# Rebalancing the shared-expert steps before and after the routed loop, and the schedule of the final token combines

A Trainium2 kernel in raw Bass, reviewed for correctness before it was run.

## The reference

~~~python
import numpy as np
import jax
import jax.numpy as jnp
def _softmax(x, axis=-1):
    return jax.nn.softmax(x, axis=axis)
def _gelu(x):
    return jax.nn.gelu(x, approximate=True)
def _silu(x):
    return jax.nn.silu(x)
def _sigmoid(x):
    return jax.nn.sigmoid(x)
def _layernorm(x, axis=-1, eps=1e-05):
    m = jnp.mean(x, axis=axis, keepdims=True)
    v = jnp.var(x, axis=axis, keepdims=True)
    return (x - m) / jnp.sqrt(v + eps)
def _scatter_add(tgt, idx, src, axis=0):
    return tgt.at[idx].add(src)
def _segment_sum(src, seg, n):
    return jax.ops.segment_sum(src, seg, n)
kernel_name = 'mk_flamingo_gated_d1_seqx_r4_3920bf'
def setup_inputs(seed: int=0):
    np.random.seed(seed)
    _w = jnp.asarray
    def _rec_inputs():
        import jax
        import jax.numpy as jnp
        _rk = jax.random.key(seed)
        x = 7.22e-05 + 1 * jax.random.normal(jax.random.fold_in(_rk, 1), (8, 100, 512), jnp.float32)
        _lenS = 100 - jax.random.randint(jax.random.fold_in(_rk, 7), (8,), 0, max(1, 100 // 4) + 1, jnp.int32)
        _lenS2 = 361 - jax.random.randint(jax.random.fold_in(_rk, 8), (8,), 0, max(1, 361 // 4) + 1, jnp.int32)
        _ctx_2048P = jax.random.normal(jax.random.fold_in(_rk, 11), (8, 16, 512), jnp.float32)
        _ctx_2048c = jax.random.dirichlet(jax.random.fold_in(_rk, 511), 0.3 * jnp.ones((16,), jnp.float32), (8, 361))
        _ctx_2048t = jnp.einsum('bsk,bkd->bsd', _ctx_2048c, _ctx_2048P)
        _ctx_2048t = _ctx_2048t * jax.lax.rsqrt(jnp.mean(jnp.square(_ctx_2048t)) + 1e-12) * 0.953939
        ctx_2048 = -0.000514642 + 1.00011 * (_ctx_2048t + 0.3 * jax.random.normal(jax.random.fold_in(_rk, 611), (8, 361, 512), jnp.float32))
        _g = jax.random.normal(jax.random.fold_in(_rk, 9001), (2, 1), jnp.float32)
        _g = jnp.sign(_g) * jnp.maximum(jnp.abs(_g), 1.0) + (_g == 0) * 1.0
        g_xattn = _g[0]
        g_ffn = _g[1]
        return (x, ctx_2048, g_xattn, g_ffn)
    x, ctx_2048, g_xattn, g_ffn = _rec_inputs()
    def _L0_xattn_setup():
        import jax, jax.numpy as jnp
        import numpy as np
        D_MODEL = 512
        NUM_HEADS = 16
        HEAD_DIM = D_MODEL // NUM_HEADS
        def _fq_sym(x, axis):
            s = jnp.max(jnp.abs(x), axis=axis, keepdims=True) / 127.0
            s = jnp.maximum(s, 1e-08)
            q = jnp.clip(jnp.round(x / s), -127.0, 127.0) * s
            return x + jax.lax.stop_gradient(q - x)
        def _fq_unsigned(x, axis):
            s = jnp.max(x, axis=axis, keepdims=True) / 255.0
            s = jnp.maximum(s, 1e-08)
            q = jnp.clip(jnp.round(x / s), 0.0, 255.0) * s
            return x + jax.lax.stop_gradient(q - x)
        key = jax.random.key(seed)
        ks = jax.random.split(key, 8)
        B, N, M, C = (2, 512, 128, D_MODEL)
        return {'x': jax.random.normal(ks[0], (B, N, C), jnp.float32), 'cond': jax.random.normal(ks[1], (B, M, C), jnp.float32), 'Wq': jax.random.normal(ks[2], (C, C), jnp.float32) * 0.02, 'bq': jnp.zeros((C,), jnp.float32), 'Wkv': jax.random.normal(ks[3], (C, 2 * C), jnp.float32) * 0.02, 'bkv': jnp.zeros((2 * C,), jnp.float32), 'Wp': jax.random.normal(ks[4], (C, C), jnp.float32) * 0.02, 'bp': jnp.zeros((C,), jnp.float32)}
    _L0_xattn_all = _L0_xattn_setup()
    _L0_xattn_in = {k: v for k, v in _L0_xattn_all.items() if k in ('Wq', 'bq', 'Wkv', 'bkv', 'Wp', 'bp')}
    del _L0_xattn_all
    def _L0_ffn_setup():
        import jax, jax.numpy as jnp
        import numpy as np
        DIM = 512
        INTER = 352
        E = 16
        TOPK = 4
        G = 4
        TOPK_G = 2
        N_SHARED = 2
        SHARED_INTER = N_SHARED * INTER
        ROUTE_SCALE = 1.0
        def _moe_forward(x, Wg, W1, W3, W2, Ws1, Ws3, Ws2):
            B, S, D = x.shape
            xt = x.reshape(-1, D)
            T = xt.shape[0]
            scores = jax.nn.softmax(xt @ Wg.T, axis=-1)
            sg = scores.reshape(T, G, E // G)
            group_scores = sg.max(axis=-1)
            gidx = jax.lax.top_k(group_scores, TOPK_G)[1]
            gmask = jax.nn.one_hot(gidx, G, dtype=jnp.float32).sum(axis=1) > 0
            masked = jnp.where(gmask[:, :, None], sg, -jnp.inf).reshape(T, E)
            topi = jax.lax.top_k(masked, TOPK)[1]
            weights = jnp.take_along_axis(scores, topi, axis=1) * ROUTE_SCALE
            combine = jnp.zeros((T, E), xt.dtype).at[jnp.arange(T)[:, None], topi].add(weights)
            h = jax.nn.silu(jnp.einsum('td,eid->eti', xt, W1)) * jnp.einsum('td,eid->eti', xt, W3)
            expert_out = jnp.einsum('eti,edi->etd', h, W2)
            y = jnp.einsum('etd,te->td', expert_out, combine)
            z = jax.nn.silu(xt @ Ws1.T) * (xt @ Ws3.T) @ Ws2.T
            return (y + z).reshape(B, S, D)
        key = jax.random.key(seed)
        ks = jax.random.split(key, 8)
        s = 0.02
        x = jax.random.normal(ks[0], (1, 512, DIM), dtype=jnp.float32)
        Wg = jax.random.normal(ks[1], (E, DIM), dtype=jnp.float32) * s
        W1 = jax.random.normal(ks[2], (E, INTER, DIM), dtype=jnp.float32) * s
        W3 = jax.random.normal(ks[3], (E, INTER, DIM), dtype=jnp.float32) * s
        W2 = jax.random.normal(ks[4], (E, DIM, INTER), dtype=jnp.float32) * s
        Ws1 = jax.random.normal(ks[5], (SHARED_INTER, DIM), dtype=jnp.float32) * s
        Ws3 = jax.random.normal(ks[6], (SHARED_INTER, DIM), dtype=jnp.float32) * s
        Ws2 = jax.random.normal(ks[7], (DIM, SHARED_INTER), dtype=jnp.float32) * s
        return {'x': x, 'Wg': Wg, 'W1': W1, 'W3': W3, 'W2': W2, 'Ws1': Ws1, 'Ws3': Ws3, 'Ws2': Ws2}
    _L0_ffn_all = _L0_ffn_setup()
    _L0_ffn_in = {k: v for k, v in _L0_ffn_all.items() if k in ('Wg', 'W1', 'W3', 'W2', 'Ws1', 'Ws3', 'Ws2')}
    del _L0_ffn_all
    return {'x': x, 'ctx_2048': ctx_2048, 'g_xattn': g_xattn, 'g_ffn': g_ffn, 'L0_xattn_Wq': _L0_xattn_in['Wq'], 'L0_xattn_bq': _L0_xattn_in['bq'], 'L0_xattn_Wkv': _L0_xattn_in['Wkv'], 'L0_xattn_bkv': _L0_xattn_in['bkv'], 'L0_xattn_Wp': _L0_xattn_in['Wp'], 'L0_xattn_bp': _L0_xattn_in['bp'], 'L0_ffn_Wg': _L0_ffn_in['Wg'], 'L0_ffn_W1': _L0_ffn_in['W1'], 'L0_ffn_W3': _L0_ffn_in['W3'], 'L0_ffn_W2': _L0_ffn_in['W2'], 'L0_ffn_Ws1': _L0_ffn_in['Ws1'], 'L0_ffn_Ws3': _L0_ffn_in['Ws3'], 'L0_ffn_Ws2': _L0_ffn_in['Ws2']}
def reference(x, ctx_2048, g_xattn, g_ffn, L0_xattn_Wq, L0_xattn_bq, L0_xattn_Wkv, L0_xattn_bkv, L0_xattn_Wp, L0_xattn_bp, L0_ffn_Wg, L0_ffn_W1, L0_ffn_W3, L0_ffn_W2, L0_ffn_Ws1, L0_ffn_Ws3, L0_ffn_Ws2):
    import jax
    import jax.numpy as jnp
    def _L0_xattn_ref(x, cond, Wq, bq, Wkv, bkv, Wp, bp):
        import jax, jax.numpy as jnp
        import numpy as np
        D_MODEL = 512
        NUM_HEADS = 16
        HEAD_DIM = D_MODEL // NUM_HEADS
        def _fq_sym(x, axis):
            s = jnp.max(jnp.abs(x), axis=axis, keepdims=True) / 127.0
            s = jnp.maximum(s, 1e-08)
            q = jnp.clip(jnp.round(x / s), -127.0, 127.0) * s
            return x + jax.lax.stop_gradient(q - x)
        def _fq_unsigned(x, axis):
            s = jnp.max(x, axis=axis, keepdims=True) / 255.0
            s = jnp.maximum(s, 1e-08)
            q = jnp.clip(jnp.round(x / s), 0.0, 255.0) * s
            return x + jax.lax.stop_gradient(q - x)
        B, N, C = x.shape
        H, hd = (NUM_HEADS, HEAD_DIM)
        q = (x @ Wq + bq).reshape(1, B * N, H, hd)
        kv = (cond @ Wkv + bkv).reshape(1, -1, 2, H, hd)
        k, v = (kv[:, :, 0], kv[:, :, 1])
        scale = 1.0 / np.sqrt(hd).astype(np.float32)
        q = jnp.transpose(q * scale, (0, 2, 1, 3))
        k = jnp.transpose(k, (0, 2, 1, 3))
        v = jnp.transpose(v, (0, 2, 1, 3))
        q = _fq_sym(q, axis=-1)
        k = _fq_sym(k, axis=-1)
        v = _fq_sym(v, axis=2)
        attn = jnp.einsum('bhqd,bhkd->bhqk', q, k)
        attn = jax.nn.softmax(attn.astype(jnp.float32), axis=-1)
        attn = _fq_unsigned(attn, axis=-1)
        out = jnp.einsum('bhqk,bhkd->bhqd', attn, v)
        out = jnp.transpose(out, (0, 2, 1, 3)).reshape(B, N, C)
        return out @ Wp + bp
    def _L0_ffn_ref(x, Wg, W1, W3, W2, Ws1, Ws3, Ws2):
        import jax, jax.numpy as jnp
        import numpy as np
        DIM = 512
        INTER = 352
        E = 16
        TOPK = 4
        G = 4
        TOPK_G = 2
        N_SHARED = 2
        SHARED_INTER = N_SHARED * INTER
        ROUTE_SCALE = 1.0
        def _moe_forward(x, Wg, W1, W3, W2, Ws1, Ws3, Ws2):
            B, S, D = x.shape
            xt = x.reshape(-1, D)
            T = xt.shape[0]
            scores = jax.nn.softmax(xt @ Wg.T, axis=-1)
            sg = scores.reshape(T, G, E // G)
            group_scores = sg.max(axis=-1)
            gidx = jax.lax.top_k(group_scores, TOPK_G)[1]
            gmask = jax.nn.one_hot(gidx, G, dtype=jnp.float32).sum(axis=1) > 0
            masked = jnp.where(gmask[:, :, None], sg, -jnp.inf).reshape(T, E)
            topi = jax.lax.top_k(masked, TOPK)[1]
            weights = jnp.take_along_axis(scores, topi, axis=1) * ROUTE_SCALE
            combine = jnp.zeros((T, E), xt.dtype).at[jnp.arange(T)[:, None], topi].add(weights)
            h = jax.nn.silu(jnp.einsum('td,eid->eti', xt, W1)) * jnp.einsum('td,eid->eti', xt, W3)
            expert_out = jnp.einsum('eti,edi->etd', h, W2)
            y = jnp.einsum('etd,te->td', expert_out, combine)
            z = jax.nn.silu(xt @ Ws1.T) * (xt @ Ws3.T) @ Ws2.T
            return (y + z).reshape(B, S, D)
        return _moe_forward(x, Wg, W1, W3, W2, Ws1, Ws3, Ws2)
    x = x + jnp.tanh(g_xattn[0]) * _L0_xattn_ref(_layernorm(x, axis=-1), ctx_2048, L0_xattn_Wq, L0_xattn_bq, L0_xattn_Wkv, L0_xattn_bkv, L0_xattn_Wp, L0_xattn_bp)
    x = x + jnp.tanh(g_ffn[0]) * _L0_ffn_ref(_layernorm(x, axis=-1), L0_ffn_Wg, L0_ffn_W1, L0_ffn_W3, L0_ffn_W2, L0_ffn_Ws1, L0_ffn_Ws3, L0_ffn_Ws2)
    return x
_drawn_inputs = setup_inputs
def setup_inputs(seed=0):
    import zlib
    import numpy as np
    out = dict(_drawn_inputs(seed))
    spreads = {'L0_xattn_bq': (0.0, 2.0), 'L0_xattn_bkv': (0.0, 0.1), 'L0_xattn_bp': (0.0, 0.1)}
    factors = {'L0_xattn_Wq': 8.0,
     'L0_ffn_Wg': 7.315,
     'L0_ffn_W1': 6.132,
     'L0_ffn_W3': 6.106,
     'L0_ffn_W2': 6.09,
     'L0_ffn_Ws1': 8.0,
     'L0_ffn_Ws3': 8.0,
     'L0_ffn_Ws2': 8.0}
    for name, (base, spread) in spreads.items():
        noise = np.random.default_rng([zlib.crc32(name.encode()), seed]).standard_normal(out[name].shape)
        drawn = base * np.exp(spread * noise) if base else spread * noise
        out[name] = jnp.asarray(drawn.astype(out[name].dtype))
    for name, factor in factors.items():
        out[name] = (out[name] * factor).astype(out[name].dtype)
    return out
~~~

## The kernel before

This version passed the check below.

Parts that the change does not touch are left out, as marked.

~~~python
import math
from contextlib import ExitStack
import concourse.bass as bass
from concourse import mybir
def gated_xattn_moe_kernel(
    nc: bass.Bass,
    x: bass.AP,
    ctx_t: bass.AP,
    g_xattn: bass.AP,
    g_ffn: bass.AP,
    wq: bass.AP,
    bq: bass.AP,
    wkv: bass.AP,
    bkv: bass.AP,
    wp: bass.AP,
    bp: bass.AP,
    wg_t: bass.AP,
    w_up: bass.AP,
    w_down: bass.AP,
    out: bass.AP,
):
    f32, bf16, i16 = mybir.dt.float32, mybir.dt.bfloat16, mybir.dt.int16
    ALU, ACT, AX = mybir.AluOpType, mybir.ActivationFunctionType, mybir.AxisListType
    P = 128
    NTOK, D = x.shape
    DC = D // P
    NKEY = ctx_t.shape[2]
    H, HD = 16, 32
    HG = P // HD
    NG = H // HG
    T = (NTOK + P - 1) // P
    TAIL = NTOK - (T - 1) * P
    KT = (NKEY + P - 1) // P
    KPAD = KT * P
    E = wg_t.shape[2]
    EX = w_up.shape[0]
    INTER = w_up.shape[2] // (2 * DC)
    IC = w_down.shape[2] // D
    IW = [min(P, INTER - P * c) for c in range(IC)]
    EG, TOPG, TOPK = 4, 2, 4
    SHARED = EX - E
    MAXT = (NTOK * TOPK - E) // P + E + 1
    MINT = NTOK * TOPK // P
    SU = SHARED * T
    PRE = 10
    POST = SU - PRE
    COMBINED = [[], [0], [1, 2], [3, 4], [5, 6]]
    POS_STEP = 3
    POS, TOT = T * E, 2 * T * E
    LN_EPS = 1e-5
    QSCALE = 1.0 / math.sqrt(HD)
    LOG255 = math.log(255.0)
    BANK = 512
    BANK_SPANS = lambda banks: [(a * BANK, min(b * BANK, NKEY) - a * BANK) for a, b in zip(banks, banks[1:])]
    MAX_SPANS, MAX_BANK = BANK_SPANS([0, 2, 3, 5, 6]), [0, 2]
    EXP_SPANS, EXP_BANK = BANK_SPANS([0, 2, 4, 6]), [3, 5]
    NM, NE, OUT_BANK = len(MAX_SPANS), len(EXP_SPANS), 7
    ctx = ExitStack()
    with ctx:
        def sb(name, shape, dt):
            return ctx.enter_context(nc.sbuf_tensor(name, shape, dt))
        def sem(name):
            return ctx.enter_context(nc.semaphore(name))
        key_parts = nc.dram_tensor("key_parts", [KPAD, H * P], bf16, kind="Internal").ap()
        expert_in = nc.dram_tensor("expert_in", [(MAXT + 1) * P, D], f32, kind="Internal").ap()
        expert_out = nc.dram_tensor("expert_out", [(MAXT + 1) * P, D], f32, kind="Internal").ap()
        ZEROED = [(expert_in, a) for a in range(MAXT + 1)]
        ZEROED += [(expert_out, a) for a in range(MINT, MAXT + 1)]
        arena_a = sb("arena_a", [P, DC * KPAD], f32)
        arena_b = sb("arena_b", [P, 4608], f32)
        x_sb = sb("x_sb", [P, T, D], f32)
        w_qkv = sb("w_qkv", [P, 3, DC, D], f32)
        bias_rows = sb("bias_rows", [P, 3, D], f32)
        bv_col = sb("bv_col", [P, NG], f32)
        xt = sb("xt", [P, T * D], f32)
        q_t = sb("q_t", [P, H, T * P], bf16)
        v_q = sb("v_q", [P, KT, D], bf16)
        proj_f = sb("proj_f", [P, 2, D], f32)
        proj_i = sb("proj_i", [P, 2, D], i16)
        proj_d = sb("proj_d", [P, 2, D], f32)
        proj_r = sb("proj_r", [P, 2, D], f32)
        parts = sb("parts", [P, 2, H, HG, HD], bf16)
        ident = sb("ident", [P, P], f32)
        gates = sb("gates", [P, 2], f32)
        wg_sb = sb("wg_sb", [P, DC, E], f32)
        stats = sb("stats", [P, T, 6], f32)
        mean_var = sb("mean_var", [P, T, 2], f32)
        std = sb("std", [P, T], f32)
        amax = sb("amax", [P, 2, H], f32)
        step = sb("step", [P, 2, H], f32)
        inv_step = sb("inv_step", [P, 2, H], f32)
        v_amax = sb("v_amax", [P, NG], f32)
        v_part = sb("v_part", [P, (NKEY + BANK - 1) // BANK], f32)
        v_step = sb("v_step", [P, NG], f32)
        v_inv = sb("v_inv", [P, NG], f32)
        q_step = sb("q_step", [P, H, T], f32)
        tail_step = sb("tail_step", [P, NG], f32)
        neg_tail_step = sb("neg_tail_step", [P, NG], f32)
        tail_sums = sb("tail_sums", [P, NG, NE], f32)
        tail_inv = sb("tail_inv", [P, NG], f32)
        neg_q_step = sb("neg_q_step", [P, H, T], f32)
        span_max = sb("span_max", [P, 2, NM], f32)
        row_max = sb("row_max", [P, 2], f32)
        exp_bias = sb("exp_bias", [P, 2], f32)
        exp_sums = sb("exp_sums", [P, H, T, NE], f32)
        inv_sum = sb("inv_sum", [P, H, T], f32)
        logit = sb("logit", [P, T, E], f32)
        score = sb("score", [P, T, E], f32)
        tok = sb("tok", [P, T], f32)
        grp = sb("grp", [P, T, EG], f32)
        grp_rank = sb("grp_rank", [P, T, EG], f32)
        rank = sb("rank", [P, T, E], f32)
        sel = sb("sel", [P, T, E], f32)
        sel_before = sb("sel_before", [P, T, E], f32)
        sel_total = sb("sel_total", [P, E], f32)
        slot_of = sb("slot_of", [P, T, E], f32)
        slot_j = sb("slot_j", [P, TOPK, T], f32)
        slot_i = sb("slot_i", [P, TOPK, T], mybir.dt.int32)
        weight_j = sb("weight_j", [P, TOPK, T], f32)
        valid = sb("valid", [P, 1], f32)
        count = sb("count", [P, E], f32)
        thresholds = sb("thresholds", [P, T - 1], f32)
        tiles_of = sb("tiles_of", [P, E], f32)
        first_tile = sb("first_tile", [P, E], f32)
        end_tile = sb("end_tile", [P, E], f32)
        tile_no = sb("tile_no", [P, MAXT], f32)
        tile_expert = sb("tile_expert", [P, MAXT], f32)
        tile_tmp = sb("tile_tmp", [P, MAXT], f32)
        n_pairs = sb("n_pairs", [P, 2], mybir.dt.int32)
        weight_col = sb("weight_col", [P, MAXT], mybir.dt.int32)
        weight_need = sb("weight_need", [P, MAXT], mybir.dt.int32)
        end_step = sb("end_step", [P, E], mybir.dt.int32)
        iota_i = sb("iota_i", [P, MAXT], mybir.dt.int32)
        upper = sb("upper", [P, P], f32)
        ones = sb("ones", [P, P], f32)
        before = sb("before", [P, E, E], f32)
        before_g = sb("before_g", [P, EG, EG], f32)
        ps = ctx.enter_context(nc.psum_tensor("ps", [P, 8, BANK], f32))
        ps_flat = ps[:, :, :].rearrange("p b n -> p (b n)")
        ctx_sb = arena_a[:, :].rearrange("p (k n) -> p k n", k=DC)
        def bf_view(a, cols):
            return arena_a[:, a:a + cols // 2].bitcast(bf16)
        half = KPAD // 2
        k_t = [w_qkv[:, 1 + i, :, :].rearrange("p k n -> p (k n)").bitcast(bf16)[:, 0:KPAD] for i in range(2)]
        k_t[1:1] = [bf_view(half * i, KPAD) for i in range(2)]
        k_t += [arena_b[:, half * i:half * (i + 1)].bitcast(bf16) for i in range(2)]
        NK = len(k_t)
        attn_tail = bias_rows[:, 0, 0:NG * HD].rearrange("p (g d) -> p g d", g=NG)
        p_int = [arena_a[:, half * (2 + i):half * (3 + i)].bitcast(i16) for i in range(2)]
        p_bf = [bf_view(half * (4 + i), KPAD) for i in range(2)]
        p_t = [bf_view(half * (6 + i), KPAD).rearrange("p (c q) -> p c q", q=P) for i in range(2)]
        UPC, DNC = 2 * DC * INTER, IC * D
        SLOT = UPC + DNC
        x_rows = xt[:, 0:2 * D].rearrange("p (b d) -> p b d", b=2)
        xe_t = xt[:, 2 * D:4 * D].rearrange("p (b k q) -> p b k q", b=2, k=DC)
        y_rows = xt[:, 4 * D:6 * D].rearrange("p (b d) -> p b d", b=2)
        xn = arena_b[:, 0:T * D].rearrange("p (t d) -> p t d", t=T)
        v_f = arena_b[:, 0:KPAD]
        v_i = arena_b[:, KPAD:KPAD + half].bitcast(i16)
        v_b = arena_b[:, KPAD:KPAD + half].bitcast(bf16)
        v_fs = [v_f, xt[:, 0:KPAD]]
        x_t = xt[:, :].rearrange("p (k q) -> p k q", k=DC)
        attn = xt[:, :].rearrange("p (t d) -> p t d", t=T)
        q_f32 = q_t[:, :, :].rearrange("p h q -> p (h q)").bitcast(f32)
        attn_t = q_f32[:, 0:DC * T * P].rearrange("p (k q) -> p k q", k=DC)
        x2_t = q_f32[:, DC * T * P:2 * DC * T * P].rearrange("p (k q) -> p k q", k=DC)
        y_sb = v_q[:, :, :].rearrange("p c d -> p (c d)").bitcast(f32)[:, 0:T * D].rearrange("p (t d) -> p t d", t=T)
        wp_sb = w_qkv[:, 0, :, :]
        h_act = proj_f
        h_mul = proj_d
        h_t = proj_r
        v_q32 = v_q[:, :, :].rearrange("p c d -> p (c d)").bitcast(f32)
        rank_tmp = arena_a[:, 2 * SLOT:2 * SLOT + T * E * E].rearrange("p (t e f) -> p t e f", t=T, e=E)
        rank_eq = v_q32[:, T * D:T * D + T * E * E].rearrange("p (t e f) -> p t e f", t=T, e=E)
        part_words = parts[:, :, :, :, :].rearrange("p b h g d -> p (b h g d)").bitcast(f32)
        past = part_words[:, 0:MAXT * E].rearrange("p (s e) -> p s e", e=E)
        prefix = part_words[:, MAXT * E:(MAXT + E) * E].rearrange("p (e f) -> p e f", f=E)
        over = part_words[:, (MAXT + E) * E:(MAXT + E + T - 1) * E].rearrange("p (e t) -> p e t", e=E)
        pick = part_words[:, (MAXT + E + T - 1) * E:(MAXT + E + 2 * T - 1) * E].rearrange("p (t e) -> p t e", e=E)
        NGATHER = 8
        gathered = arena_b[:, 0:NGATHER * D].rearrange("p (b d) -> p b d", b=NGATHER)
        s_x = [sem(f"x_in_{t}") for t in range(T)]
        s_wq, s_wk, s_wv, s_wp, s_small = map(sem, ["wq_in", "wk_in", "wv_in", "wp_in", "small_in"])
        s_ctx = sem("ctx_in")
        s_pad = sem("pads_zeroed")
        s_ident = sem("ident_ready")
        s_var = sem("variance_ready")
        s_std = sem("std_ready")
        s_xn = sem("normed_ready")
        s_tr = sem("transposes_done")
        s_xt = sem("transposed_copied")
        s_proj = sem("projection_done")
        s_pf = sem("projection_read")
        s_kd = sem("dequantised_ready")
        s_hi = sem("high_part_ready")
        s_rest = sem("rest_ready")
        s_mid = sem("middle_part_ready")
        s_parts = sem("low_part_ready")
        s_qi = sem("query_integers_ready")
        s_qt = [sem("query_transposed_0"), sem("query_transposed_1")]
        s_kp = [sem("key_parts_stored_0"), sem("key_parts_stored_1")]
        s_vps = sem("value_product_done")
        s_vf = sem("values_copied")
        s_vi = sem("value_integers_made")
        s_vb = sem("value_integers_ready")
        s_vq = sem("values_transposed")
        s_buf = sem("attention_pads_zeroed")
        s_kt = [sem(f"keys_in_{i}") for i in range(NK)]
        s_tail = sem("tail_steps_in")
        s_tout = sem("tail_outputs_in")
        s_tnorm = sem("tail_outputs_normalised")
        s_qa = sem("scores_for_max_done")
        s_qb = sem("scores_for_exp_done")
        s_max = sem("span_maximum_done")
        s_row = sem("row_maximum_done")
        s_bias = sem("exp_bias_ready")
        s_exp = sem("exp_done")
        s_conv = sem("probabilities_ready")
        s_pt = [sem("probabilities_transposed_0"), sem("probabilities_transposed_1")]
        s_av = sem("head_output_done")
        s_ao = sem("head_output_copied")
        s_attn = sem("attention_normalised")
        s_otr = sem("attention_transposes_done")
        s_ot = sem("attention_transposed_copied")
        s_out = sem("out_projection_done")
        s_x1 = sem("residual_ready")
        s_gate = sem("gate_values_ready")
        s_lg = sem("logits_done")
        s_lgc = sem("logits_centred")
        s_sc = sem("score_exps_done")
        s_sel = sem("selection_ready")
        s_pos = sem("positions_done")
        s_rows = sem("token_rows_ready")
        s_slots = sem("slots_ready")
        s_zero = sem("zeros_ready")
        s_xz = sem("expert_in_zeroed")
        s_scat = [sem(f"tokens_scattered_{j}") for j in range(TOPK)]
        s_win = [sem("weights_in_0"), sem("weights_in_1")]
        s_wready = sem("expert_weights_ready")
        s_xr = [sem("expert_rows_in_0"), sem("expert_rows_in_1")]
        s_xtr = sem("expert_rows_transposes_done")
        s_xec = sem("expert_rows_transposed_copied")
        s_h = sem("up_products_done")
        s_silu = sem("silu_done")
        s_hm = sem("hidden_ready")
        s_htr = sem("hidden_transposes_done")
        s_ht = sem("hidden_transposed_copied")
# ... lines 248 to 261 left out
        NV = (NKEY + BANK - 1) // BANK
        NP = T + KT
        def spread(a, shape):
            return a.unsqueeze(2).to_broadcast(shape)
        GT = HG * (T - 1) + 1
        NTILE = NG * GT
# ... lines 268 to 272 left out
        def _(sp):
# ... lines 274 to 352 left out
            for n in range(2, EX + 1):
                weights_ready(n - 1)
                if n - 2 < SHARED:
                    sp.wait_ge(s_y, min(T * (n - 1), PRE))
                else:
                    if n - 2 == SHARED:
                        sp.wait_ge(s_slots, 1)
                    e = n - 2 - SHARED
                    sp.wait_ge(s_y, sp.value_load(end_step[0:1, e:e + 1], min_val=1, max_val=PRE + MAXT))
                    sp.sem_inc(s_sp, 1)
                load_weights(n)
# ... lines 364 to 370 left out
        def _(pe):
# ... lines 372 to 522 left out
            def shared(u, number, t, column_of, column_before):
# ... lines 524 to 531 left out
                if u:
                    down(number - 1, column_before, 1 - q)
            for u in range(PRE):
                part, t = divmod(u, T)
                if u == POS_STEP:
# ... lines 537 to 545 left out
            def routed(s, q, col, need, col_before, look_up):
                u = PRE + s
                src = lambda k: xe_t[:, q, k, :]
                pe.wait_ge(s_wready, need)
# ... lines 550 to 558 left out
            def pair(b, first):
                s0, s1 = b * 2, b * 2 + 1
                before = ((PRE - 1) // T % 2) * SLOT if first else column(s0 - 1)
                c0, need0 = column(s0), needed(s0)
                c1, need1 = routed(s0, 0, c0, need0, before, lambda: (column(s1), needed(s1)))
# ... lines 564 to 571 left out
            for k in range(POST):
                shared(PRE + k, pairs * 2 + PRE + k, T - POST + k, (EX % 2) * SLOT,
                       (EX % 2) * SLOT if k else last_column)
            transpose_hidden(pairs * 2 + SU - 1, 1)
            down(pairs * 2 + SU - 1, (EX % 2) * SLOT, 1)
        @block.scalar
        def _(act):
# ... lines 579 to 670 left out
            act.wait_ge(s_xz, 16 * len(ZEROED))
            for u in range(PRE):
                if u:
                    copy_hidden(u - 1, (u - 1) % 2)
                silu(u, u % 2)
            copy_rows(0, 0)
            def routed(s, q):
                copy_hidden(PRE + s - 1, 1 - q)
                silu(PRE + s, q)
                copy_rows(s + 1, 1 - q)
            act.wait_ge(s_slots, 1)
            pairs = act.value_load(n_pairs[0:1, 0:1], min_val=(MINT + 1) // 2, max_val=MAXT // 2)
            with act.Fori(0, pairs) as b:
                for q in range(2):
                    routed(b * 2 + q, q)
            for u in range(PRE, SU):
                copy_hidden(pairs * 2 + u - 1, (u - 1) % 2)
                silu(pairs * 2 + u, u % 2)
            copy_hidden(pairs * 2 + SU - 1, 1)
        @block.vector
        def _(dve):
# ... lines 692 to 870 left out
            def place_tokens():
# ... lines 872 to 881 left out
                link(v.tensor_tensor(end_tile[:, :], first_tile[:, :], tiles_of[:, :], ALU.add))
                link(v.tensor_scalar(end_step[:, :], end_tile[:, :], float(PRE), None, ALU.add))
                for less in range(2):
                    link(v.tensor_scalar(n_pairs[:, less:less + 1], end_tile[:, E - 1:E], 0.5, 0.25 - less, ALU.mult, ALU.add))
# ... lines 886 to 918 left out
            def keep_routed(s, q, stored):
                dve.wait_ge(s_y, PRE + s + 1)
                if stored is not None:
                    dve.wait_ge(s_ys[q], stored)
                v.tensor_copy(y_rows[:, q, :], ps[:, 6 + (PRE + q) % 2, :]).then_inc(s_ya, 1)
            for u in range(PRE):
                gate(u, u % 2)
                if u:
# ... lines 927 to 935 left out
                if u == POS_STEP + 1:
                    place_weights()
                    weigh_ranks()
            gate(PRE, 0)
            keep_shared(PRE - 1, PRE - 1)
            gate(PRE + 1, 1)
            keep_routed(0, 0, None)
            pairs = dve.value_load(n_pairs[0:1, 0:1], min_val=(MINT + 1) // 2, max_val=MAXT // 2)
            before_last = dve.value_load(n_pairs[0:1, 1:2], min_val=(MINT + 1) // 2 - 1, max_val=MAXT // 2 - 1)
            def keep_pair(b, first):
                gate(PRE + b * 2, 0)
                keep_routed(b * 2 - 1, 1, None if first else (b - 1) * 16)
                gate(PRE + b * 2 + 1, 1)
                keep_routed(b * 2, 0, b * 16)
            keep_pair(1, True)
            with dve.Fori(2, pairs) as b:
                keep_pair(b, False)
            def combine(t):
# ... lines 954 to 963 left out
                v.scalar_tensor_tensor(y_sb[0:rows, t, :], y_sb[0:rows, t, :], gates[0:rows, 1:2],
                                       x_sb[0:rows, t, :], ALU.mult, ALU.add).then_inc(s_store, 1)
            for u in range(PRE, SU):
                gate(pairs * 2 + u, u % 2)
                if u == PRE:
                    keep_routed(pairs * 2 - 1, 1, before_last * 16)
                else:
                    keep_shared(u - 1, pairs * 2 + u - 1)
                for t in COMBINED[u - PRE]:
                    combine(t)
            keep_shared(SU - 1, pairs * 2 + SU - 1)
            dve.wait_ge(s_ya, pairs * 2 + SU)
            for t in COMBINED[POST]:
                combine(t)
        @block.gpsimd
        def _(pool):
# ... lines 980 to 1035 left out
            def store_rows(s, q):
                pool.wait_ge(s_ya, PRE + s + 1)
                pool.dma_start(expert_out[bass.ds(s * P, P), :], y_rows[:, q, :]).then_inc(s_ys[q], 16)
            load_rows(0, 0)
# ... lines 1040 to 1064 left out
def kernel(**inputs):
# ... lines 1066 to 1069 left out
    P = 128
    a = {k: _np.asarray(v) for k, v in inputs.items()}
    x, ctx = a["x"], a["ctx_2048"]
    D = x.shape[-1]
    DC = D // P
    w1, w3, w2 = a["L0_ffn_W1"], a["L0_ffn_W3"], a["L0_ffn_W2"]
    E, I = w1.shape[:2]
# ... lines 1077 to 1079 left out
    IC = (I + P - 1) // P
# ... lines 1081 to 1105 left out
    args = [nc.dram_tensor(f"in_{k}", v.shape, _mybir.dt.from_np(v.dtype), kind="ExternalInput").ap()
            for k, v in laid.items()]
    args.append(nc.dram_tensor("out_0", laid["x"].shape, _mybir.dt.float32, kind="ExternalOutput").ap())
# ... lines 1109 to 1112 left out
~~~

## The change

The feed-forward part runs fourteen shared-expert steps (two halves of the shared weights over seven token tiles) around a runtime loop of routed-expert tiles. The change runs eight of them before the routed loop instead of ten and leaves six for after it. More PE work then covers the storing and gathering of routed results at the end. The table that says after which late step each token tile is combined and stored is stretched to seven entries to match.

~~~diff
--- before.py
+++ after.py
@@ -41,11 +41,11 @@
     SHARED = EX - E
     MAXT = (NTOK * TOPK - E) // P + E + 1
     MINT = NTOK * TOPK // P
     SU = SHARED * T
-    PRE = 10
+    PRE = 8
     POST = SU - PRE
-    COMBINED = [[], [0], [1, 2], [3, 4], [5, 6]]
+    COMBINED = [[], [], [0], [1, 2], [3, 4], [5], [6]]
     POS_STEP = 3
     POS, TOT = T * E, 2 * T * E
     LN_EPS = 1e-5
     QSCALE = 1.0 / math.sqrt(HD)
~~~

## The check

The check is the build for the chip, then a run in the instruction-level simulator with its race detector on. The run must end, and the outputs must be finite and agree with the reference within bounds. The ways it can end:

A. it passes
B. a data race: two accesses to the same memory (SBUF, PSUM or DRAM) that nothing orders, a PSUM bank conflict among them
C. a semaphore race: a wait that different increments can meet, or an increment or clear that is not ordered with a wait and can change what the wait sees
D. deadlock or hang: instructions wait on each other for ever, whether the build finds the cycle, the simulator stops, or the run times out
E. NaN or inf turns up in an output or on the way
F. wrong values: finite, but they differ from the reference by more than the check allows
G. a read of memory that was never written or still holds another tile's data, or an access out of bounds
H. the build refuses the kernel: no space, an operand or instruction that the hardware rules do not allow, or a check of the builder such as low-precision accumulation
I. the chip stops the program with an error

## The review, before the run

Sizes: NTOK = 800, so T = 7. The shared width of 704 is twice INTER, so SHARED = 2, EX = 18 and SU = 14. PRE goes from 10 to 8 and POST from 4 to 6. MAXT is 41.

**Step to tile mapping: safe.** Before the loop, `divmod(u, T)` gives part 0 for u = 0..6 and part 1, tile 0 for u = 7. After it, `T - POST + k` gives tiles 1..6, so all fourteen units are covered once.

**Parity: safe.** PRE stays even, so `6 + (PRE + q) % 2` and the `u % 2` buffers agree with the literal 0 and 1 in `gate(PRE, 0)` and `gate(PRE + 1, 1)`. `(PRE - 1) // T % 2` is still 1.

**Weight slots: safe.** For n = 2, SP waits for `s_y` of min(7, 8) = 7. That count is reached by `down(6)` inside `shared(7)`, the last early step, so there is no cycle. For n = 3 it waits for 8, reached by `down(7)` in the first routed step. `end_step` adds PRE, and the `value_load` bound uses PRE too. Expert 0's weights are hidden less well, which only costs time.

**Position work: safe.** `POS_STEP` and `POS_STEP + 1` are 3 and 4, both below 8.

**Counts: safe.** `s_ya` gets 8 + 2·pairs + 6 = 2·pairs + SU, which the last DVE wait asks for. COMBINED has POST + 1 = 7 entries and names each tile once.

**Availability of y_sb in program order: right.** In iteration u, units up to u-1 have been kept. Tile t is final after unit 7 + t, so t ≤ u - 8. The lists give 0 at u = 10, 1 and 2 at 11, 3 and 4 at 12, 5 at 13, and 6 after the loop.

**Completion of y_sb on DVE: doubtful.** Program order alone does not make a same-engine read after write safe; the Trainium skill's VectorE page says that the pipeline drain is no visibility fence and a semaphore is needed. The kernel follows this: it has `link(...)`, and DVE waits on its own `s_ya` before the last combines.

Before the change, the orderings can be closed as follows. This assumes that PE's `down(n)` waits for the keep of unit n-2, which used the same bank, and that `combine` chains its updates with `link`.
- At u = 13, `keep_shared(12)` waits for `down(12)`, which implies that unit 10 is kept. That covers tile 3.
- Tile 4 follows the linked operations of `combine(3)`.
- Tiles 5 and 6 come after `dve.wait_ge(s_ya, pairs * 2 + SU)`.

After the change:
- u = 10, tile 0 (unit 7): implied by `down(9)`.
- u = 11, tile 1 (unit 8): implied by `down(10)`. Tile 2 follows the links of `combine(1)`.
- u = 12, tile 3 (unit 10): the links of `combine(1)` and `combine(2)` ran after that keep. Tile 4 (unit 11) follows the links of `combine(3)`.
- u = 13, tile 5 (unit 12): `keep_shared(u - 1, pairs * 2 + u - 1)` writes `y_sb[:, 5, :]`, and `combine(5)` is the very next DVE work. `down(12)` implies only unit 10. The gather for tile 5 depends on earlier combines, not on this keep. The list `[5]` puts no linked operation in between, and the `s_ya` wait stands after the loop.

If the first update in `combine` reads `y_sb`, as an accumulation of weighted gathered rows would, it reads the write of the instruction just before it with no wait. The body of `combine` is not shown. However, the explicit `s_ya` wait would be redundant if `combine` or `keep_shared` already waited. In-order simulation would still give good numbers, so the race detector would be what reports it.

**Numerics and shapes: unchanged.** The same sums are taken with the same operands.

**Least trust:** the fifth entry after the first in COMBINED, `[5]`, paired with `keep_shared` in the same trip.

Chances: A 0.28, B 0.61, C 0.03, D 0.03, E 0.01, F 0.01, G 0.01, H 0.02, I 0.00.

Forecast: B.

## The result

The version failed with a data race.

~~~text
RaceCondition: Single-core race (core 0)
READ(v_q) without proper synchronization with prior op WRITE(v_q) which is DVE instruction #1228, but this READ is only synchronized with DVE instructions through #1225.
Prior Instruction I-10688 : DVE TensorTensor wait:S[down_product_read]>=R[DVE_tmp_10613] out=[dt.float32@v_q_set+2560:[[5888, 128], [1, 512]]] in=[dt.float32@ps_set+3072:[[4096, 128], [1, 512]], dt.float32@v_q_set+2560:[[5888, 128], [1, 512]]] op=AluOpType.add  update:S[down_product_read]++1
Current Instruction I-10690 : DVE TensorScalarPtr wait:S[outputs_gathered_4]>=48 out=[dt.float32@v_q_set+2560:[[5888, 128], [1, 512]]] in=[dt.float32@arena_b_set+2048:[[4608, 128], [1, 512]], dt.float32@weight_j_set+5:[[28, 128], [1, 1]], dt.float32@v_q_set+2560:[[5888, 128], [1, 512]]] op0=AluOpType.mult reverse0=False op1=AluOpType.add reverse1=False apply_transpose=False is_tensor_scalar_addr=False is_scalar_tensor_tensor=True is_tensor_tensor_scan=False negate_second_output=False  update:S[output_combined]++1
~~~

## The repair

A later version passed the same check. Against the failing version:

~~~diff
--- before.py
+++ after.py
@@ -963,18 +963,20 @@
                 dve.wait_ge(s_comb, (t + 1) * TOPK)
                 v.scalar_tensor_tensor(y_sb[0:rows, t, :], y_sb[0:rows, t, :], gates[0:rows, 1:2],
                                        x_sb[0:rows, t, :], ALU.mult, ALU.add).then_inc(s_store, 1)
             for u in range(PRE, SU):
                 gate(pairs * 2 + u, u % 2)
                 if u == PRE:
                     keep_routed(pairs * 2 - 1, 1, before_last * 16)
                 else:
                     keep_shared(u - 1, pairs * 2 + u - 1)
+                if COMBINED[u - PRE]:
+                    dve.wait_ge(s_ya, pairs * 2 + u)
                 for t in COMBINED[u - PRE]:
                     combine(t)
             keep_shared(SU - 1, pairs * 2 + SU - 1)
             dve.wait_ge(s_ya, pairs * 2 + SU)
             for t in COMBINED[POST]:
                 combine(t)
         @block.gpsimd
         def _(pool):
             p = nc.gpsimd
~~~

## Why

The fault is the pairing of `PRE = 8` with the sixth list of `COMBINED`, the entry `[5]`. The late DVE loop keeps unit u-1 and then combines the tiles of `COMBINED[u - PRE]`, with no wait of its own between the two.

**Which trip.** The message gives the offset 2560 in rows of 5888 fp32 words. That is 5 · 512, so the bytes are `y_sb` tile 5, which is laid over `v_q`. Tile 5 gets its second half from unit 7 + 5 = 12. The prior instruction reads `ps_set+3072`, which is 6 · 512, bank 6, and 6 + 12 % 2 = 6. It is therefore the add of `keep_shared(12)`, issued at u = 13.

The current instruction multiplies by `weight_j_set+5`. That is rank 0 of tile 5, the first update of `combine(5)`. Its wait `S[outputs_gathered_4]>=48` fits gather number 5 · 4 + 0 = 20: slot 20 % 8 = 4, third use, 3 · 16 = 48. With `PRE = 8`, `COMBINED[13 - 8]` is `[5]`, so write and read belong to the same trip.

**Why nothing orders them.** The wait printed on the read is for its gathered rows. The add does carry a wait on `down_product_read`, but that wait stands before the add. At that point at most 2·pairs + 12 increments can have been made, so it can only speak for earlier keeps. The add is DVE instruction #1228, and the read is known to follow DVE instructions through #1225 only. A place earlier in the same queue does not count as completion.

**Why the old schedule passed.** With `PRE = 10` no trip combined the tile it had just kept. Tile 0 (unit 7) came at u = 11, tiles 1 and 2 (units 8, 9) at u = 12, and tiles 3 and 4 (units 10, 11) at u = 13. Tiles 5 and 6 stood behind `dve.wait_ge(s_ya, pairs * 2 + SU)`.

The new table combines tiles 0 to 5 one trip earlier, closer to their keeps. At u = 12 the trip keeps unit 11 and combines tile 4, which is unit 11 as well. `combine(3)` runs in between, and the run got past that trip. At u = 13 no other combine runs in between.

**The repair.** The line that cures it is `dve.wait_ge(s_ya, pairs * 2 + u)`, placed after the keep and before the combines. When `keep_shared(u - 1, ...)` finishes, `s_ya` has 8 increments from the early units, 2·pairs from the routed tiles and u - 8 from the late units, which makes 2·pairs + u. The wait is met only when the add just issued has completed.

The increments come from earlier DVE instructions, so the wait cannot block itself. This is a real ordering, and it does not merely quiet the check.

`if COMBINED[u - PRE]:` only skips the wait at u = 8 and u = 9, where nothing is combined. At u = 10, 11 and 12 the wait is stronger than the failing run showed to be needed. `PRE` and `COMBINED` stay as changed, so the new split is not wrong in itself.

**Not settled.** The bodies of `combine` and `keep_shared` are left out, so what #1225 is, and which wait covers it, cannot be read. Moving 5 into the last list, behind the final wait, should also remove this pair; that was not run.

## On a chip

It could do harm on a chip: the Trainium skill's VectorE page says the drain between two Vector instructions does not make a same-engine read after write safe, and reports stale trailing columns measured where the second operation read just the tail of the tile. Here the read starts at the first column, so how much of it would be stale is not known. If the gathered rows had already landed, `combine(5)` could read part of tile 5 before the last shared product was added and so lose it there. This exact pair of instructions was not run on a chip.

## The review in hindsight

The forecast and the place were right. The deciding step was to write down, for every late trip, which unit had just been kept and which tile was combined next, and to ask what completed the keep. That isolated u = 13: "The list `[5]` puts no linked operation in between, and the `s_ya` wait stands after the loop." It also explained why tile 4 at u = 12 would get by behind `combine(3)`, which fits a run that first complained at tile 5.

One statement was too loose. The review said the late `s_ya` wait would be redundant "if `combine` or `keep_shared` already waited". The tool shows that `keep_shared`'s add does wait on `down_product_read`. Since that wait precedes the add, it says nothing about the add's own completion. Where a wait stands matters as much as whether there is one. The ordering through PE's bank reuse was stated as an assumption, and the message neither confirms nor refutes it.

## What to carry to other kernels

When a schedule table moves a consumer closer to its producer, list for each trip the last write to each buffer and the first read after it. Then find the wait that completes that write, even when both instructions run on the Vector engine. A wait attached to the producer says nothing about the producer's own completion. Linked operations that happen to stand in between can cover a pair, and that cover can disappear when a list shrinks to a single entry.
